# A change to a kernel

A Trainium2 kernel in raw Bass. Each change is traced through the code before it is run; then its result is given, and at the end why.

## The inputs

From the reference program:

~~~python
kernel_name = 'mk_metaformer_d1_conv_nchw256_r2_008c9d'
~~~

The reference program's inputs, by name, type and shape:

~~~text
x: float32 [4, 128, 32, 32]
L0_conv_qkv_cmp_w: float32 [128, 384]
L0_conv_qkv_cmp_b: float32 [384]
L0_conv_qkv_slc_w: float32 [128, 384]
L0_conv_qkv_slc_b: float32 [384]
L0_conv_cmpk_w1: float32 [2048, 256]
L0_conv_cmpk_b1: float32 [256]
L0_conv_cmpk_w2: float32 [256, 128]
L0_conv_cmpk_b2: float32 [128]
L0_conv_cmpv_w1: float32 [2048, 256]
L0_conv_cmpv_b1: float32 [256]
L0_conv_cmpv_w2: float32 [256, 128]
L0_conv_cmpv_b2: float32 [128]
L0_conv_pos_embed: float32 [1, 16, 128]
L0_conv_win_qkv_w: float32 [128, 384]
L0_conv_win_qkv_b: float32 [384]
L0_conv_win_proj_w: float32 [128, 128]
L0_conv_win_proj_b: float32 [128]
L0_conv_win_bias_table: float32 [169, 4]
L0_conv_proj_cmp_w: float32 [128, 128]
L0_conv_proj_cmp_b: float32 [128]
L0_conv_proj_slc_w: float32 [128, 128]
L0_conv_proj_slc_b: float32 [128]
L0_conv_gate_w1: float32 [128, 32]
L0_conv_gate_b1: float32 [32]
L0_conv_gate_w2: float32 [32, 3]
L0_conv_gate_b2: float32 [3]
L0_ffn_Wr: float32 [128, 8]
L0_ffn_br: float32 [8]
L0_ffn_ln_g: float32 [8, 128]
L0_ffn_ln_b: float32 [8, 128]
L0_ffn_W1: float32 [8, 128, 512]
L0_ffn_b1: float32 [8, 512]
L0_ffn_W2: float32 [8, 512, 128]
L0_ffn_b2: float32 [8, 128]
~~~

## The kernel

This version passes the check below. Parts that the changes do not touch are left out, as marked.

~~~python
import concourse.bass as bass
from concourse import mybir
import itertools
from contextlib import ExitStack
F32 = mybir.dt.float32
U32 = mybir.dt.uint32
ALU = mybir.AluOpType
ACT = mybir.ActivationFunctionType
AX = mybir.AxisListType
B, C, H, W = 4, 128, 32, 32
# ... lines 11 to 16 stand in the diff
NPOS = KS * KS
NBH = (H - KS) // 2 + 1
NB = NBH * NBH
M0, M1 = 128, NB - 128
# ... lines 21 to 26 left out
NQ = 4
# ... lines 28 to 40 left out
NRING = 3
PSLOT = 6
O_LAG = 6
# ... lines 44 to 52 left out
NTILE = [2 * len(g) * N // 128 + E - 1 for g in BATCH]
# ... lines 54 to 62 left out
TSTEP = 24
# ... lines 64 to 92 left out
ROW_GB, ROW_BR = ROW_STEP + TSTEP, ROW_STEP + TSTEP + 3
ROW_BASE1 = ROW_BR + E
NROW = ROW_BASE1 + E
def psum_plan():
    plan, uses = {}, [0] * 8
    def put(bank, name):
        plan[name] = (bank, uses[bank])
        uses[bank] += 1
    def around(banks):
        turn = itertools.cycle(banks)
        def fill(*names):
            for name in names:
                put(next(turn), name)
        return fill
    def scores(s, t, b):
        for k in range(2):
            put(2 * (t % 2) + k, f"S{s}{t}{'ab'[k]}@{b}")
    def turned(s, t, b):
        for k in range(2):
            put(4 + k, f"T{s}{t}{'ab'[k]}@{b}")
# ... lines 113 to 124 stand in the diff
                scores("c", t + 1, b)
            extra(*compressed_extras(b, t))
            if t >= NT + 1:
                put(0, f"SW{t - NT - 1}@{b}")
        extra = around((4, 5, 6, 7))
        if h < B:
            put(3, f"mk@{h}")
# ... lines 132 to 195 left out
    return ([f"fh{k}"] if 0 <= k - H_LAG < NALL else []) + [f"fx{k}"]
def compressed_extras(b, t):
# ... lines 198 to 207 stand in the diff
        names += [f"{n}@{prev}" for n in before_it.get(t, ())]
        names += [f"{n}@{b}" for n in late_head.get(t, ())]
    return names + [f"{n}@{b}" for n in own.get(t, ())]
# ... lines 211 to 220 left out
def build(nc, x, wqkv_c, wqkv_s, wqkv_w, w1k, w1v, w2k, w2v, gate_w1, gate_w2, projs, wr, fw1, fw2, fb1,
          fgb, fb2, bias_tab, cols_d, rows_d, ident_d, bias_d, before_d, pad_d, xs_d, z_d, t_d, out):
    plan, fills = psum_plan()
    with ExitStack() as ctx:
# ... lines 225 to 231 left out
        w1_sb = sb("w1_sb", [128, E * WPK])
# ... lines 233 to 238 left out
        gw2_sb = sb("gw2_sb", [128, NQ * 3])
# ... lines 240 to 242 left out
        before = sb("before", [128, 128])
# ... lines 244 to 246 left out
        rows = sb("rows", [128, NROW])
# ... lines 248 to 250 left out
        def col(name, p0=0, p1=128):
            return cols[p0:p1, COL[name]:COL[name] + 1]
        x_sb = sb("x_sb", [128, N])
# ... lines 254 to 270 left out
        hk = sb("hk", [128, 2, NB])
        hv = sb("hv", [128, 2, NB])
        r_gh = sb("r_gh", [128, N])
        gh = r_gh
# ... lines 275 to 277 left out
        b1k = sb("b1k", [128, 2])
# ... lines 279 to 287 left out
        PT = R[:, 0:2 * HEADS * PSLOT * 128].rearrange("p (a h n) -> p a h n", a=2, h=HEADS)
# ... lines 289 to 304 left out
        g_cmp, g_win = wx_room[:, 0:N], wx_room[:, N:2 * N]
# ... lines 306 to 339 left out
        mv = sb("mv", [128, NT, 2])
# ... lines 341 to 345 left out
        ge = sb("ge", [128, NT, 3])
# ... lines 347 to 378 left out
        w2_in, win_in, tail_in, ffn_in = sem("w2_in"), sem("win_in"), sem("tail_in"), sem("ffn_in")
# ... lines 380 to 384 left out
        xwin_ready = sem("xwin_ready")
# ... lines 386 to 394 left out
        xt_ready, xn_ready = sem("xt_ready"), sem("xn_ready")
# ... lines 396 to 409 left out
        def bank(name):
            k = plan[name][0]
            return ps[:, 512 * k:512 * k + 512]
        def filled(name):
            k, n = plan[name]
            return bank_full[k], n + 1
        def copied(name):
            k, n = plan[name]
            return bank_read[k], n + 2
        def full_sem(name):
            return bank_full[plan[name][0]]
        def read_sem(name):
            return bank_read[plan[name][0]]
# ... lines 423 to 439 left out
        def _(sp):
            sp.dma_start(x_sb[:, :], x[0, :, :]).then_inc(x_in, 16)
            sp.dma_start(ident[:, :], ident_d).then_inc(const_in, 16)
            sp.dma_start(cols[:, :], cols_d).then_inc(const_in, 16)
            sp.dma_start(rows[:, :], rows_d[0, :].partition_broadcast(128)).then_inc(const_in, 16)
# ... lines 445 to 451 left out
            sp.dma_start(w1k_sb, w1k.rearrange("(c s) n -> c s n", s=NPOS)).then_inc(wk_in, 16)
            sp.dma_start(w1v_sb, w1v.rearrange("(c s) n -> c s n", s=NPOS)).then_inc(wv_in, 16)
# ... lines 454 to 464 left out
            sp.dma_start(x_sb[:, :], x[1, :, :]).then_inc(x_in, 16)
            for b in range(B):
                if b + 2 < B:
                    sp.wait_ge(*filled(f"xt1@{b + 1}"))
                    sp.dma_start(x_sb[:, :], x[b + 2, :, :]).then_inc(x_in, 16)
# ... lines 470 to 472 left out
                for i in range(SEL_SP):
                    idx = sp.value_load(topc[0:1, i:i + 1], min_val=0, max_val=NBLK - 1)
                    sp.dma_start(xg[:, i, :], xblk[:, bass.ds(idx, 1), :].rearrange("p a s -> p (a s)")).then_inc(xg_in, 16)
                if b + 2 == B:
                    sp.wait_ge(*copied(f"mk@{b + 1}"))
                    sp.wait_ge(*copied(f"mv@{b + 1}"))
                    sp.dma_start(fw_sb[:, :, 0:HF], fw1.rearrange("e p n -> p e n")).then_inc(ffn_in, 16)
                    for c in range(HC):
                        sp.dma_start(fw_sb[:, :, W1X + C * c:W1X + C * c + C],
                                     fw2[:, C * c:C * c + C, :].rearrange("e p n -> p e n")).then_inc(ffn_in, 16)
                    sp.dma_start(fw_sb[:, :, O_B1:O_B1 + HC], fb1).then_inc(ffn_in, 16)
# ... lines 484 to 540 left out
        def _(pool):
# ... lines 542 to 545 left out
            gp.memset(gw2_sb[:, :], 0.0).then_inc(zeroed, 1)
# ... lines 547 to 549 left out
            for q in range(NQ):
                pool.dma_start(gw2_sb[GH * q:GH * q + GH, 3 * q:3 * q + 3], gate_w2).then_inc(win_in, 16)
# ... lines 552 to 555 left out
            def second_inverse_root(k, b):
                inverse_root(k)
                pool.wait_ge(rstd_ready, k + 1)
                gp.tensor_tensor(var2[:, 0, :], rstd[:, :], mv[:, :, 1], ALU.mult).then_inc(rstd2_step, 1)
# ... lines 560 to 562 left out
                gp.tensor_scalar(var2[:, 0, :], var2[:, 1, :], EPS_T, None, ALU.add).then_inc(rstd2_step, 1)
# ... lines 564 to 666 left out
        def _(act):
            sc = nc.scalar
            def copy_out(name, dst, src=None, bias=None, scale=1.0):
# ... lines 670 to 675 left out
                ins.then_inc(read_sem(name), 1)
            def image_by_tokens(h, i):
                copy_out(f"xt{i}@{h}", x_tok[h % 2][:, 4 * i:4 * i + 4, :].rearrange("p t c -> p (t c)"))
# ... lines 679 to 686 left out
            def router_input(b, i):
                copy_out(f"tt{i}@{b}", xtT[:, 512 * i:512 * i + 512])
            def window_queries(b, i):
                dst, n = wparts(qwT, i)
                copy_out(f"qw{i}@{b}", dst, bank(f"qw{i}@{b}")[:, 0:n], bias=col("bq_w"))
            def window_values(b, g):
# ... lines 693 to 699 left out
                last.then_inc(read_sem(name), 1)
            def window_keys(h, i):
                name = f"kw{i}@{h}"
                act.wait_ge(*filled(name))
                for k, (mask, bias) in enumerate((("even", "bk_we"), ("odd", "bk_wo"))):
                    dst, n = wparts(kbdw[:, k, :], i)
                    last = sc.activation(dst, bank(name)[:, 0:n], ACT.Identity, bias=col(bias), scale=col(mask))
                last.then_inc(read_sem(name), 1)
            def key_blocks(h):
                name = f"k2@{h}"
                act.wait_ge(*filled(name))
                act.wait_ge(zeroed, 5)
# ... lines 712 to 722 stand in the diff
                    last = sc.activation(hk[:, a, :], hk[:, a, :], ACT.Gelu, bias=b1k[:, a:a + 1])
                last.then_inc(hk_ready, 1)
            def gate_hidden(h):
                name = f"gh@{h}"
# ... lines 727 to 733 stand in the diff
                for h in range(HEADS):
                    name = f"S{s}{t}{'ab'[h // 2]}@{b}"
                    total = Z[:, t % NRING, h:h + 1] if s == "c" else Zs[:, t, h:h + 1]
                    last = sc.activation(Pb[t % NRING][:, h, 0:m], bank(name)[:, (h % 2) * m:(h % 2) * m + m], ACT.Exp,
                                         bias=nmx[:, t % NRING, h:h + 1], accum_out=total)
                    if h % 2:
                        last.then_inc(read_sem(name), 1)
            def second_chunk(b, s, t, m1):
                name = f"T{s}{t}b@{b}"
                act.wait_ge(*filled(name))
                dst = PT[0:m1, 1, :, 128 * (t % PSLOT):128 * (t % PSLOT) + 128]
                src = bank(name)[0:m1, :].rearrange("p (h n) -> p h n", h=HEADS)
                if s == "c":
                    sc.activation(dst, src, ACT.Copy, accum_out=impacc[0:m1, 1, t:t + 1]).then_inc(read_sem(name), 1)
                else:
                    sc.activation(dst, src, ACT.Copy).then_inc(read_sem(name), 1)
            def second_pay(b):
                act.wait_ge(xn_ready, b + 1)
                sc.activation(pay[:, 1, :, 0:C], pay[:, 0, :, 0:C], ACT.Copy).then_inc(pay2_ready, 1)
            def second_weight(b):
                act.wait_ge(ldif_ready, b + 1)
                sc.activation(ldif[:, 1, :], ldif[:, 0, :], ACT.Exp).then_inc(lexp_ready, 1)
            def opening():
# ... lines 757 to 763 left out
                for i in range(2):
                    queries(f"qc{i}@0", qT, i, 0)
# ... lines 766 to 775 stand in the diff
            def gates_by_rows(b):
                name = f"gb@{b}"
# ... lines 778 to 780 left out
            def compressed_tiles(b):
                h, prev = b + 1, b - 1
                for t in range(NT + F_LAG):
                    if t < NT:
                        exps(b, "c", t, NB)
                    if 0 <= t - C_LAG < NT:
                        second_chunk(b, "c", t - C_LAG, M1)
# ... lines 788 to 795 stand in the diff
                        for i in range(2):
                            router_input(prev, i)
                    if t == 3:
                        if h < B:
                            for i in range(2):
                                image_by_tokens(h, i)
                        if prev >= 0:
                            second_pay(prev)
# ... lines 804 to 813 stand in the diff
                            for i in range(2):
# ... lines 815 to 829 stand in the diff
                    if t == 10:
                        window_values(b, 2)
                        window_values(b, 3)
                        gates_by_channels(b, "gw", g_win)
            def window_stage(b):
                h = b + 1
                for g in range(NGRP + OW_LAG):
# ... lines 837 to 841 left out
                    if 0 <= g - PW_LAG < NGRP:
                        for p in pairs_of(g - PW_LAG):
# ... lines 844 to 846 left out
                            sc.activation(ptw[0:WTOK, p % 4, :, 0:np_],
                                          bank(name)[0:WTOK, :].rearrange("p (h n) -> p h n", h=HEADS)[:, :, 0:np_],
                                          ACT.Copy).then_inc(read_sem(name), 1)
                if h < B:
                    copy_out(f"mk@{h}", hk[:, :, :].rearrange("p a m -> p (a m)"), bank(f"mk@{h}")[:, 0:2 * NB])
            def selected_tiles(b):
                h = b + 1
                for t in range(NT + F_LAG):
# ... lines 855 to 860 left out
                    if t == O_LAG:
# ... lines 862 to 868 stand in the diff
                    if t == NT + 1 and h < B:
# ... lines 870 to 888 left out
            def expert_step(k):
# ... lines 890 to 897 left out
                for c in range(HC):
                    last = sc.activation(hT(n)[:, 128 * c:128 * c + 128], bank(f"fh{k}")[:, C * c:C * c + C], ACT.Gelu,
                                         bias=wx(n)[:, O_B1 + c:O_B1 + c + 1])
                last.then_inc(read_sem(f"fh{k}"), 1)
# ... lines 902 to 930 left out
        def _(dve):
# ... lines 932 to 950 left out
            def row_variances(eps):
# ... lines 952 to 955 left out
                ve.tensor_scalar(vpe[:, :], mv[:, :, 1], eps, None, ALU.add).then_inc(var_ready, 1)
# ... lines 957 to 963 left out
            def window_keys(h, i):
                name = f"kw{i}@{h}"
                dve.wait_ge(*filled(name))
                for k, mask in enumerate(("even", "odd")):
# ... lines 968 to 980 stand in the diff
            def gates(h):
                dve.wait_ge(gate_exp_ready, h + 1)
                link(ve.tensor_scalar(ge[:, :, :], ge[:, :, :], 1.0, None, ALU.add))
                ve.reciprocal(gtok[:, :, :], ge[:, :, :]).then_inc(gates_ready, 1)
                dve.wait_ge(gates_ready, h + 1)
# ... lines 986 to 993 left out
            def branch_output(b, s, i):
                name, scale = f"O{s}{i}@{b}", f"{'gc' if s == 'c' else 'zs'}{i}@{b}"
                dst, by = (ocT, g_cmp) if s == "c" else (osT, z_slc)
                dve.wait_ge(*copied(scale))
                dve.wait_ge(*filled(name))
                ve.tensor_tensor(dst[:, 512 * i:512 * i + 512], bank(name), by[:, 512 * i:512 * i + 512], ALU.mult)\
                  .then_inc(read_sem(name), 1)
# ... lines 1001 to 1015 left out
            def first_chunk(b, s, t):
                name = f"T{s}{t}a@{b}"
                dve.wait_ge(*filled(name))
                dst = PT[:, 0, :, 128 * (t % PSLOT):128 * (t % PSLOT) + 128]
                src = bank(name).rearrange("p (h n) -> p h n", h=HEADS)
                if s == "c":
                    ve.tensor_scalar(dst, src, 1.0, None, ALU.mult, ALU.add,
                                     accum_out=impacc[:, 0, t:t + 1]).then_inc(read_sem(name), 1)
                else:
                    ve.tensor_copy(dst, src).then_inc(read_sem(name), 1)
            def window_scores(b, g):
# ... lines 1027 to 1030 left out
                ve.scalar_tensor_tensor(
# ... lines 1032 to 1034 left out
                    op0=ALU.mult, op1=ALU.add).then_inc(read_sem(f"SW{g}@{b}"), 1)
# ... lines 1036 to 1046 left out
            def window_outputs(b, q):
# ... lines 1048 to 1057 left out
                last.then_inc(read_sem(name), 1)
            def top_blocks(b):
                name = f"imp@{b}"
                dve.wait_ge(*filled(name))
                ve.tensor_copy(imprun[0:1, 0, :], bank(name)[0:1, 0:NB]).then_inc(read_sem(name), 1)
# ... lines 1063 to 1097 left out
            def selected_values(b):
                flip(b, 1, "bv_s")
                ve.scalar_tensor_tensor(
                    out=vselT[:, :].rearrange("p (k i) -> p k i", i=NPOS), in0=kflip[:, :, 1, :],
                    scalar=col("m1"), in1=khalf[:, :, :], op0=ALU.mult, op1=ALU.add).then_inc(vselT_ready, 1)
            def image_half(b, j):
# ... lines 1104 to 1107 left out
                ve.tensor_tensor(t_tok[:, q, :].rearrange("p t c -> p (t c)"), bank(name),
                                 x_tok[b % 2][:, q, :].rearrange("p t c -> p (t c)"), ALU.add)\
                  .then_inc(read_sem(name), 1)
                dve.wait_ge(*copied(name))
                row_sums(t_tok, range(HT * j, HT * j + HT), t_ready if j and b + 1 < B else None)
            def router_logits(b):
                name = f"rt@{b}"
                dve.wait_ge(*filled(name))
                ve.tensor_tensor(lg[:, :, :], bank(name)[:, 0:NT * E].rearrange("p (t e) -> p t e", e=E),
                                 rows[:, ROW_BR:ROW_BR + E].unsqueeze(1).to_broadcast([128, NT, E]), ALU.add)\
                  .then_inc(read_sem(name), 1)
# ... lines 1119 to 1137 left out
            def router_counts(b):
# ... lines 1139 to 1147 left out
                ve.tensor_scalar(dest[:, :], dest[:, :], float(N), None, ALU.add).then_inc(dest_ready, 1)
            def ranks(b):
# ... lines 1150 to 1159 left out
                last.then_inc(read_sem(name), 1)
# ... lines 1161 to 1167 left out
            def payload(b):
                dve.wait_ge(xt_ready, b * 2 + 2)
# ... lines 1170 to 1175 left out
            def opening():
                for i in range(2):
                    dve.wait_ge(*copied(f"xt{i}@0"))
# ... lines 1179 to 1181 left out
                for i in range(2):
                    name = f"vc{i}@0"
                    dve.wait_ge(*filled(name))
                    ve.tensor_scalar(vcT[:, 16 * i:16 * i + 16, :].rearrange("p r c -> p (r c)"), bank(name),
                                     col("bv_c"), None, ALU.add).then_inc(read_sem(name), 1)
                window_keys(0, 0)
                window_keys(0, 2)
                dve.wait_ge(*filled("pb"))
                ve.tensor_copy(pos_rows, bank("pb")[:, 0:2 * C]).then_inc(read_sem("pb"), 1)
# ... lines 1191 to 1198 stand in the diff
                    if t < NT:
                        maxima(b, "c", t, NB)
                    if 1 <= t <= NT:
                        divide(b, t - 1)
                    if 0 <= t - C_LAG < NT:
# ... lines 1204 to 1216 stand in the diff
                            dve.wait_ge(*copied(f"xt{i}@{h}"))
                        row_sums(x_tok[h % 2])
# ... lines 1219 to 1222 left out
                    if t == 5 and h < B:
                        if prev >= 0:
                            dve.wait_ge(*filled(f"tt1@{prev}"))
# ... lines 1226 to 1231 stand in the diff
                        branch_output(b, "c", 0)
                    if t == 7 and prev >= 0:
# ... lines 1234 to 1240 left out
            def window_stage(b):
# ... lines 1242 to 1244 left out
                ve.tensor_reduce(impcol[0:M1, 1:2], impacc[0:M1, 1, :], AX.X, ALU.add).then_inc(impcol_ready, 1)
# ... lines 1246 to 1290 left out
            def step(ins):
# ... lines 1292 to 1305 left out
            def table_columns(q):
# ... lines 1307 to 1315 left out
                ve.tensor_tensor(tab[0:m, 1:2], tabf[0:m, 1:2], first, ALU.add).then_inc(tab_columns, 1)
            def table_rows(q):
                m, at_ = NTILE[q], NTILE[0] * q
# ... lines 1319 to 1323 left out
            def expert_step(k):
# ... lines 1325 to 1337 left out
                last.then_inc(read_sem(name), 1)
# ... lines 1339 to 1344 left out
            def result(b, halves):
                k = b % 2
                total = zz[k][0]
                for j in halves:
# ... lines 1349 to 1352 left out
                    ve.tensor_tensor(total[:, q], total[:, q], zz[k][1][:, q], ALU.add).then_inc(sum_half, 1)
                    dve.wait_ge(sum_half, 2 * b + j + 1)
                    ve.tensor_tensor(total[:, q], total[:, q], t_all[b][:, q], ALU.add).then_inc(sum_ready, 1)
# ... lines 1356 to 1403 left out
        def _(pe):
            mm, tr = nc.tensor.matmul, nc.tensor.transpose
            claimed = [0] * 8
            def claim(name):
                k, n = plan[name]
                assert n == claimed[k], (name, n, claimed[k])
                claimed[k] += 1
                pe.wait_ge(bank_read[k], n + 1)
            def transposes(name, srcs, k, m):
                claim(name)
                for j, src in enumerate(srcs):
                    last = tr(bank(name)[0:m, k * j:k * j + k], src, ident[0:k, 0:k])
                last.then_inc(full_sem(name), 1)
            def project(name, weights, rhs, n):
                claim(name)
# ... lines 1419 to 1428 stand in the diff
                    transposes(f"xh{i}@{h}", [xhat_tok[:, 4 * i + j, :] for j in range(4)], 128, 128)
            def block_projection(h, name, k):
# ... lines 1431 to 1433 left out
            def slc_queries(h):
                for i in range(2):
                    project(f"qs{i}@{h}", qkvs_sb[:, 0:C], pixels(i), 512)
            def gate_hidden(h):
# ... lines 1438 to 1442 left out
                last.then_inc(full_sem(name), 1)
            def window_projection(b, name, k, i):
                w0, nw = WPARTS[i]
                project(f"{name}{i}@{b}", qkvw_sb[:, C * k:C * k + C], xwin[:, w0:w0 + nw, 0:WTOK], nw * WTOK)
            def window_values(b, g):
# ... lines 1448 to 1453 left out
                last.then_inc(full_sem(name), 1)
            def key_layer(h, steps_):
                for step in steps_:
                    a, s = divmod(step, NPOS)
                    if step == 0:
                        for i in range(2):
                            pe.wait_ge(*copied(f"kc{i}@{h}"))
                        claim(f"mk@{h}")
                    r, c = divmod(s, KS)
                    last = mm(bank(f"mk@{h}")[:, NB * a:NB * a + NB], w1k_sb[:, s, C * a:C * a + C],
                              kcT[:, r:r + 2 * NBH - 1:2, c:c + 2 * NBH - 1:2],
                              start=(s == 0), stop=(s == NPOS - 1))
                    if step == 2 * NPOS - 1:
                        last.then_inc(full_sem(f"mk@{h}"), 1)
# ... lines 1468 to 1483 stand in the diff
                else:
                    pe.wait_ge(*copied(f"mk@{h}"))
                name = f"k2@{h}"
                claim(name)
# ... lines 1488 to 1503 stand in the diff
                        last = mm(bank(name)[0:m, C * i:C * i + C], hv[:, a, M0 * i:M0 * i + m], w2v_sb[:, a, :],
                                  start=(a == 0), stop=(a == 1))
                last.then_inc(full_sem(name), 1)
            def scores(b, s, t, m):
                q = qT if s == "c" else qTs
                for k in range(2):
# ... lines 1510 to 1512 left out
                    mm(bank(name)[:, 0:2 * m], q[p0:p0 + 64, 128 * t:128 * t + 128],
                       kbd[p0:p0 + 64, :, 0:m], start=True, stop=True).then_inc(full_sem(name), 1)
            def first_scores(h):
                pe.wait_ge(*copied(f"qc1@{h}"))
                pe.wait_ge(*copied(f"k2@{h}"))
# ... lines 1518 to 1526 left out
            def branch_output(b, s, i, chunks):
# ... lines 1528 to 1539 left out
                last.then_inc(full_sem(name), 1)
            def window_scores(b, g):
# ... lines 1542 to 1545 left out
                for i, p in enumerate(pairs_of(g)):
                    for j, w in enumerate(windows_of(p)):
                        for k in range(2):
# ... lines 1549 to 1552 left out
                            if i == len(pairs_of(g)) - 1 and j == len(windows_of(p)) - 1:
                                last.then_inc(wscore_half if k else full_sem(f"SW{g}@{b}"), 1)
            def window_turns(b, q):
                pe.wait_ge(wprob_ready, b * NGRP + q + 1)
                for i, p in enumerate(pairs_of(q)):
# ... lines 1558 to 1565 left out
                    last.then_inc(full_sem(name), 1)
            def window_outputs(b, q):
# ... lines 1568 to 1577 left out
                last.then_inc(full_sem(name), 1)
            def gates_by_channels(b, which, i):
                pe.wait_ge(gates_ready, b + 1)
                for j in range(2):
                    transposes(f"{which}{j}@{b}", [gtok[:, HT * j + t, i:i + 1].to_broadcast([128, 128]) for t in range(HT)], 128, 128)
# ... lines 1583 to 1587 left out
            def two_branches_by_tokens(b, j):
                if j == 0:
                    pe.wait_ge(*copied(f"gb@{b}"))
# ... lines 1591 to 1595 left out
                for t in range(HT):
                    for i, src in ((0, ocT), (2, owT)):
                        mm(bank(f"pj{j}@{b}")[:, C * t:C * t + C], src[:, 128 * (HT * j + t):128 * (HT * j + t) + 128],
                           proj_sb[:, i, :], start=False, stop=False)
            def third_branch_by_tokens(b, j):
                pe.wait_ge(*copied(f"Os{j}@{b}"))
                for t in range(HT):
# ... lines 1603 to 1612 stand in the diff
                name = f"rt@{b}"
                claim(name)
                pe.nop(nofuse=True)
                for t in range(NT):
                    last = mm(bank(name)[:, E * t:E * t + E], xtT[:, 128 * t:128 * t + 128], wr_sb[:, :],
                              start=True, stop=True)
                last.then_inc(full_sem(name), 1)
            def ranks(b):
                pe.wait_ge(picks_ready, b + 1)
                name = f"rk@{b}"
                claim(name)
                mm(bank(name)[:, 0:NT * E], before[:, :], picks[:, :, :], start=True, stop=False)
                last = mm(bank(name)[:, 0:NT * E], ones[:, :], cum[:, 0:NT, :], start=False, stop=True)
                if last_of_batch(b):
# ... lines 1627 to 1633 stand in the diff
                block_projection(0, "vc", 2)
                block_projection(0, "qc", 0)
                pe.wait_ge(win_in, 16 * (1 + NQ))
                gate_hidden(0)
                pe.wait_ge(xwin_ready, 1)
                for i in range(len(WPARTS)):
                    window_projection(0, "kw", 1, i)
# ... lines 1641 to 1647 left out
                last.then_inc(full_sem("pb"), 1)
                key_layer(0, range(2 * NPOS))
                pe.wait_ge(*copied("pb"))
                claim("pc")
                for a in range(2):
                    last = mm(bank("pc")[:, a:a + 1], pos_rows[:, C * a:C * a + C], col("quads"),
# ... lines 1654 to 1663 stand in the diff
                h, prev = b + 1, b - 1
                for t in range(NT + F_LAG):
                    if 0 <= t - T_LAG < NT:
                        turned_probabilities(b, "c", t - T_LAG, (M0, M1))
                    if t + 1 < NT:
                        scores(b, "c", t + 1, NB)
# ... lines 1670 to 1710 stand in the diff
                        if prev >= 0:
                            ranks(prev)
                    if t == 10:
                        window_values(b, 2)
                        window_values(b, 3)
                        gates_by_channels(b, "gw", 2)
                    if t >= NT + 1:
                        if t == NT + 1:
                            for i in range(len(WPARTS)):
                                pe.wait_ge(*copied(f"qw{i}@{b}"))
                                pe.wait_ge(*copied(f"kw{i}@{b}"))
                            pe.nop(nofuse=True)
                        window_scores(b, t - NT - 1)
            def window_stage(b):
# ... lines 1725 to 1731 left out
                mm(bank(name)[0:1, M0:NB], impcol[0:M1, 1:2], ident[0:M1, 0:M1], start=True, stop=True)\
                    .then_inc(full_sem(name), 1)
                branch_output(b, "c", 1, (M0, M1))
                for g in range(W_EARLY, NGRP + OW_LAG):
# ... lines 1736 to 1751 left out
                    if g == SEL_STEP:
# ... lines 1753 to 1760 left out
                        last.then_inc(full_sem(name), 1)
            def selected_tiles(b):
                h = b + 1
                for t in range(NT + F_LAG):
                    if 0 <= t - T_LAG < NT:
                        turned_probabilities(b, "s", t - T_LAG, (128, 128))
# ... lines 1767 to 1773 stand in the diff
                    if t == O_LAG + 1:
                        pe.wait_ge(*copied(f"vt@{b}"))
                        pe.nop(nofuse=True)
                        branch_output(b, "s", 0, (128, 128))
                    if t == O_LAG:
# ... lines 1779 to 1799 left out
            def table_rows(q):
# ... lines 1801 to 1806 left out
                last.then_inc(full_sem(f"tb{q}"), 1)
            def expert_step(k):
                n = k - H_LAG
                if 0 <= n < NALL:
# ... lines 1811 to 1817 left out
                    last.then_inc(full_sem(f"fh{k}"), 1)
# ... lines 1819 to 1836 left out
                last.then_inc(full_sem(name), 1)
# ... lines 1838 to 1841 left out
            def last_seam_and_experts(b):
                two_branches_by_tokens(b, 1)
                branch_output(b, "s", 1, (128, 128))
                expert_step(STEP_OS)
# ... lines 1846 to 1852 stand in the diff
                        ranks(b)
# ... lines 1854 to 1870 left out
def kernel(**inputs):
# ... lines 1872 to 1876 left out
    def put(name, v):
        v = v.reshape(-1)
        cols[:v.size, COL[name]] = v
# ... lines 1880 to 1883 left out
    for s, k in (("c", "cmp"), ("s", "slc"), ("w", "win")):
        bias = p[f"qkv_{k}_b" if s != "w" else "win_qkv_b"]
# ... lines 1886 to 1901 left out
    put("gate_b1", np.tile(p["gate_b1"], NQ))
# ... lines 1903 to 1912 left out
    rows = np.zeros((1, NROW), np.float32)
# ... lines 1914 to 1920 left out
    biases = np.zeros((HT, 3, HT, C), np.float32)
# ... lines 1922 to 1950 left out
~~~

## The check

Each version is built for the chip and then run in the instruction-level simulator with its race detector on. The run must end, and the outputs must be finite and agree with the reference within bounds. A version can fail by a data race, a semaphore race, a deadlock, NaN or inf, wrong values, a read of memory that it has not written, or a refusal by the build. The simulator fills memory that was never written with NaN and refuses most reads of bytes that still belong to an earlier tile. The race detector takes semaphore waits and drains, with what follows from them, as order. Queue order serves between TensorE's matmuls and transposes, except in the row-tile case below; on another engine it does not order a compute instruction's write after an earlier compute instruction's read, whatever the distance. It also counts as data races, when nothing orders them, two engines on one PSUM bank and 32-partition quadrant, reads included; two matmuls from different row tiles of one tiling mode into one bank and quadrant; and two Pool instructions in which different Q7 cores both read or both write the same 16 partitions, the cores being counted from each operand's start partition. A wait on an engine's compute instruction covers its earlier compute instructions. Most reads of SBUF or PSUM bytes last written under another tensor's name are refused, padding included.

## Change 1, to the kernel above

~~~diff
--- before.py
+++ after.py
@@ -11,6 +11,7 @@
 N = H * W
 NT = N // 128
 HT = NT // 2
+MW_SLOTS = 4
 HEADS, HD = 4, 32
 SCALE = HD ** -0.5
 KS = 4
@@ -113,12 +114,16 @@
     late = around((6, 0, 1, 2, 3, 7, 4, 5))
     every = around(range(8))
     every(*(f"{n}@0" for n in ("xt0", "xt1", "xh0", "xh1", "kc0", "kc1", "vc0", "vc1", "qc0", "qc1", "gh",
-                               "kw0", "kw1", "kw2")), "pb", "mk@0", "pc", "mv@0", "k2@0", "gv@0")
+                               "kw0", "kw1", "kw2")), "pb", "mk@0", "pc", "mv@0", "k2@0")
     scores("c", 0, 0)
     for b in range(B):
         h = b + 1
-        extra = around((6, 7))
+        put(6, f"mw@{b}")
         for t in range(NT + F_LAG):
+            if t == 0:
+                extra = around((7,))
+            if t == MW_SLOTS:
+                extra = around((7, 6))
             if 0 <= t - T_LAG < NT:
                 turned("c", t - T_LAG, b)
             if t + 1 < NT:
@@ -198,10 +203,10 @@
     h, prev = b + 1, b - 1
     following = {3: ("xt0", "xt1"), 6: ("xh0", "xh1"), 8: ("kc0", "kc1"), 9: ("vc0", "vc1")}
     before_it = {2: ("tt0", "tt1"), 3: ("rt",), 9: ("rk",)}
-    late_head = {0: ("gv", "kw0"), 1: ("kw1",), 4: ("kw2",)}
-    own = {1: ("vw0",), 4: ("gc0", "gc1"), 5: ("qs0", "qs1", "qw0"), 6: ("qw1",), 7: ("vw1", "qw2"),
-           8: ("gb",), 10: ("vw2", "vw3", "gw0", "gw1")}
-    names = [f"Oc0@{b}"] if t == O_LAG + 1 else []
+    late_head = {0: ("kw0",), 1: ("kw1",), 4: ("kw2",)}
+    own = {1: ("vw0",), 4: ("qs0", "qs1"), 5: ("gv", "qw0"), 6: ("gc0", "gc1"), 7: ("vw1", "qw1"),
+           8: ("gb", "qw2"), 10: ("vw2", "vw3", "gw0", "gw1")}
+    names = [f"Oc0@{b}"] if t == O_LAG + 1 else [f"gg@{b}"] if t == 0 else []
     if h < B:
         names += [f"{n}@{h}" for n in following.get(t, ())]
     if prev >= 0:
@@ -712,11 +717,16 @@
                 for k, (mask, bias) in enumerate((("even", "b2ke"), ("odd", "b2ko"))):
                     last = sc.activation(kbd[:, k, 0:NB], bank(name)[:, 0:NB], ACT.Identity, bias=col(bias), scale=col(mask))
                 last.then_inc(read_sem(name), 1)
-            def hidden_from_bank(name, dst, biases):
+            def hidden_keys_from_bank(h):
+                name = f"mk@{h}"
                 act.wait_ge(*filled(name))
                 for a in range(2):
-                    last = sc.activation(dst[:, a, :], bank(name)[:, NB * a:NB * a + NB], ACT.Gelu, bias=biases[a])
+                    last = sc.activation(hk[:, a, :], bank(name)[:, NB * a:NB * a + NB], ACT.Gelu, bias=b1k[:, a:a + 1])
                 last.then_inc(read_sem(name), 1)
+            def hidden_values(h, a):
+                name = f"{('mv', 'mw')[a]}@{h}"
+                act.wait_ge(*filled(name))
+                sc.activation(hv[:, a, :], bank(name)[:, 0:NB], ACT.Gelu, bias=col(f"b1v{a}")).then_inc(read_sem(name), 1)
             def hidden_keys_in_place(h):
                 act.wait_ge(*copied(f"mk@{h}"))
                 for a in range(2):
@@ -727,7 +737,7 @@
                 act.wait_ge(*filled(name))
                 sc.activation(gh[:, 0:QTOK], bank(name)[:, 0:QTOK], ACT.Gelu, bias=col("gate_b1")).then_inc(read_sem(name), 1)
             def gate_exp(h):
-                act.wait_ge(*copied(f"gv@{h}"))
+                act.wait_ge(*copied(f"gg@{h}"))
                 sc.activation(ge[:, :, :], ge[:, :, :], ACT.Exp, scale=-1.0).then_inc(gate_exp_ready, 1)
             def exps(b, s, t, m):
                 act.wait_ge(max_ready, b * 2 * NT + (NT if s == "s" else 0) + t + 1)
@@ -766,10 +776,9 @@
                 gate_hidden(0)
                 window_keys(0, 1)
                 act.wait_ge(*copied("pc"))
-                hidden_from_bank("mk@0", hk, [b1k[:, a:a + 1] for a in range(2)])
-                hidden_from_bank("mv@0", hv, [col(f"b1v{a}") for a in range(2)])
+                hidden_keys_from_bank(0)
+                hidden_values(0, 0)
                 key_blocks(0)
-                gate_exp(0)
             def gates_by_channels(b, which, dst):
                 for i in range(2):
                     copy_out(f"{which}{i}@{b}", dst[:, 512 * i:512 * i + 512])
@@ -788,8 +797,8 @@
                     if t == 0 and prev >= 0:
                         window_keys(b, 0)
                     if t == 1:
+                        gate_exp(b)
                         if prev >= 0:
-                            gate_exp(b)
                             window_keys(b, 1)
                         window_values(b, 0)
                     if t == 2 and prev >= 0:
@@ -804,10 +813,10 @@
                     if t == 4:
                         if prev >= 0:
                             window_keys(b, 2)
-                        gates_by_channels(b, "gc", g_cmp)
-                    if t == 5:
+                        hidden_values(b, 1)
                         for i in range(2):
                             queries(f"qs{i}@{b}", qTs, i, 1)
+                    if t == 5:
                         window_queries(b, 0)
                     if t == 6:
                         if h < B:
@@ -815,15 +824,16 @@
                                 pixels(h, i)
                         if prev >= 0:
                             second_weight(prev)
-                        window_queries(b, 1)
+                        gates_by_channels(b, "gc", g_cmp)
                     if t == 7:
                         window_values(b, 1)
-                        window_queries(b, 2)
+                        window_queries(b, 1)
                     if t == 8:
                         if h < B:
                             for i in range(2):
                                 block_keys(h, i)
                         gates_by_rows(b)
+                        window_queries(b, 2)
                     if t == 9 and h < B:
                         for i in range(2):
                             block_values(h, i)
@@ -862,7 +872,7 @@
                         selected_scales(b, 0)
                     if t == NT and h < B:
                         hidden_keys_in_place(h)
-                        hidden_from_bank(f"mv@{h}", hv, [col(f"b1v{a}") for a in range(2)])
+                        hidden_values(h, 0)
                         gate_hidden(h)
                     if t == NT + 1:
                         selected_scales(b, 1)
@@ -968,13 +978,17 @@
                     dst, n = wparts(kbdw[:, k, :], i)
                     last = ve.tensor_scalar(dst, bank(name)[:, 0:n], col("bk_w"), col(mask), ALU.add, ALU.mult)
                 last.then_inc(read_sem(name), 1)
-            def compressed_values_and_gates(h):
+            def gate_logits(h):
+                name = f"gg@{h}"
+                dve.wait_ge(*filled(name))
+                for j in range(NT // NQ):
+                    at_ = 3 * NQ * j
+                    last = ve.tensor_tensor(ge[:, j:NT:NT // NQ, :], bank(name)[:, at_:at_ + 3 * NQ].rearrange("p (q g) -> p q g", g=3),
+                                            rows[:, ROW_GB:ROW_GB + 3].unsqueeze(1).to_broadcast([128, NQ, 3]), ALU.add)
+                last.then_inc(read_sem(name), 1)
+            def compressed_values(h):
                 name = f"gv@{h}"
                 dve.wait_ge(*filled(name))
-                for j in range(NT // NQ):
-                    at_ = 2 * C + 3 * NQ * j
-                    ve.tensor_tensor(ge[:, j:NT:NT // NQ, :], bank(name)[:, at_:at_ + 3 * NQ].rearrange("p (q g) -> p q g", g=3),
-                                     rows[:, ROW_GB:ROW_GB + 3].unsqueeze(1).to_broadcast([128, NQ, 3]), ALU.add)
                 ve.tensor_tensor(v_sb[:, 0, :], bank(name)[:, 0:C], rows[:, ROW_B2V:ROW_B2V + C], ALU.add)
                 ve.tensor_tensor(v_sb[0:M1, 1, :], bank(name)[0:M1, C:2 * C], rows[0:M1, ROW_B2V:ROW_B2V + C],
                                  ALU.add).then_inc(read_sem(name), 1)
@@ -1191,8 +1205,6 @@
                 dve.wait_ge(*filled("pc"))
                 ve.tensor_tensor(b1k[:, :], bank("pc")[:, 0:2], cols[:, COL["b1k0"]:COL["b1k0"] + 2], ALU.add)\
                   .then_inc(read_sem("pc"), 1)
-                compressed_values_and_gates(0)
-                gates(0)
             def compressed_tiles(b):
                 h, prev = b + 1, b - 1
                 for t in range(NT + F_LAG):
@@ -1204,13 +1216,14 @@
                         first_chunk(b, "c", t - C_LAG)
                     if t == 0 and prev >= 0:
                         row_variances(EPS_T)
-                        compressed_values_and_gates(b)
                     if t == 1 and prev >= 0:
                         dve.wait_ge(*filled(f"xh1@{b}"))
                         normalised(2 * prev + 2, t_tok, xt_tok, xt_ready)
                     if t == 2 and prev >= 0:
                         payload(prev)
-                    if t == 3 and prev >= 0:
+                    if t == 0:
+                        gate_logits(b)
+                    if t == 3:
                         gates(b)
                     if t == 3 and h < B:
                         for i in range(2):
@@ -1226,6 +1239,8 @@
                         normalised(2 * b + 1, x_tok[h % 2], xhat_tok, xhat_tok_ready)
                     if t == 5 and prev >= 0:
                         router_maxima(prev)
+                    if t == 5:
+                        compressed_values(b)
                     if t == 6 and prev >= 0:
                         router_choices(prev)
                     if t == O_LAG + 1:
@@ -1419,10 +1434,9 @@
                 mm(bank(name)[:, 0:n], weights, rhs, start=True, stop=True).then_inc(full_sem(name), 1)
             def pixels(i):
                 return xhatT[:, 16 * i:16 * i + 16, :]
-            def image_by_tokens(h):
+            def image_by_tokens(h, i):
                 pe.wait_ge(x_in, h * 16 + 16)
-                for i in range(2):
-                    transposes(f"xt{i}@{h}", [x_sb[:, 512 * i + 128 * j:512 * i + 128 * j + 128] for j in range(4)], 128, 128)
+                transposes(f"xt{i}@{h}", [x_sb[:, 512 * i + 128 * j:512 * i + 128 * j + 128] for j in range(4)], 128, 128)
             def normalised_image(h):
                 for i in range(2):
                     pe.wait_ge(xhat_tok_ready, h * 2 + i + 1)
@@ -1468,16 +1482,21 @@
             def value_layer(h, steps_):
                 for step in steps_:
                     a, s = divmod(step, NPOS)
+                    name = f"{('mv', 'mw')[a]}@{h}"
                     if step == 0:
                         for i in range(2):
                             pe.wait_ge(*copied(f"vc{i}@{h}"))
-                        claim(f"mv@{h}")
+                    if s == 0:
+                        claim(name)
                     r, c = divmod(s, KS)
-                    last = mm(bank(f"mv@{h}")[:, NB * a:NB * a + NB],
+                    last = mm(bank(name)[:, 0:NB],
                               w1v_sb[:, s, C * a:C * a + C], vcT[:, r:r + 2 * NBH - 1:2, c:c + 2 * NBH - 1:2],
                               start=(s == 0), stop=(s == NPOS - 1))
-                    if step == 2 * NPOS - 1:
-                        last.then_inc(full_sem(f"mv@{h}"), 1)
+                    if s == NPOS - 1:
+                        last.then_inc(full_sem(name), 1)
+            def value_part(h, t, j):
+                at_ = NPOS + NPOS // MW_SLOTS * t + NPOS // MW_SLOTS // 2 * j
+                value_layer(h, range(at_, at_ + NPOS // MW_SLOTS // 2))
             def compressed_keys(h):
                 if h > 0:
                     pe.wait_ge(hk_ready, h)
@@ -1488,16 +1507,21 @@
                 for a in range(2):
                     last = mm(bank(name)[:, 0:NB], w2k_sb[:, a, :], hk[:, a, :], start=(a == 0), stop=(a == 1))
                 last.then_inc(full_sem(name), 1)
-            def compressed_values_and_gates(h):
-                name = f"gv@{h}"
+            def gate_logits(h):
+                name = f"gg@{h}"
                 pe.wait_ge(*copied(f"gh@{h}"))
                 claim(name)
                 pe.nop(nofuse=True)
                 for j in range(NT // NQ):
-                    at_ = 2 * C + 3 * NQ * j
-                    mm(bank(name)[:, at_:at_ + 3 * NQ], gh[:, 128 * j:128 * j + 128], gw2_sb[:, :],
-                       start=True, stop=True)
+                    at_ = 3 * NQ * j
+                    last = mm(bank(name)[:, at_:at_ + 3 * NQ], gh[:, 128 * j:128 * j + 128], gw2_sb[:, :],
+                              start=True, stop=True)
+                last.then_inc(full_sem(name), 1)
+            def compressed_values(h):
+                name = f"gv@{h}"
                 pe.wait_ge(*copied(f"mv@{h}"))
+                pe.wait_ge(*copied(f"mw@{h}"))
+                claim(name)
                 pe.nop(nofuse=True)
                 for i, m in enumerate((M0, M1)):
                     for a in range(2):
@@ -1603,10 +1627,9 @@
                     last = mm(bank(f"pj{j}@{b}")[:, C * t:C * t + C], osT[:, 128 * (HT * j + t):128 * (HT * j + t) + 128],
                               proj_sb[:, 1, :], start=False, stop=(t == HT - 1))
                 last.then_inc(full_sem(f"pj{j}@{b}"), 1)
-            def router_input(b):
-                for i in range(2):
-                    pe.wait_ge(xt_ready, b * 2 + i + 1)
-                    transposes(f"tt{i}@{b}", [xt_tok[:, 4 * i + j, :] for j in range(4)], 128, 128)
+            def router_input(b, i):
+                pe.wait_ge(xt_ready, b * 2 + i + 1)
+                transposes(f"tt{i}@{b}", [xt_tok[:, 4 * i + j, :] for j in range(4)], 128, 128)
             def router_logits(b):
                 for i in range(2):
                     pe.wait_ge(*copied(f"tt{i}@{b}"))
@@ -1627,7 +1650,8 @@
                     last = mm(bank(name)[:, NT * E:NT * E + E], ones[:, :], cum[:, NT, :], start=True, stop=True)
                 last.then_inc(full_sem(name), 1)
             def opening():
-                image_by_tokens(0)
+                for i in range(2):
+                    image_by_tokens(0, i)
                 normalised_image(0)
                 pe.wait_ge(proj_in, 32)
                 block_projection(0, "kc", 1)
@@ -1654,10 +1678,9 @@
                               start=True, stop=True)
                 last.then_inc(full_sem("pc"), 1)
                 pe.wait_ge(wv_in, 16)
-                value_layer(0, range(2 * NPOS))
+                value_layer(0, range(NPOS))
                 pe.wait_ge(w2_in, 32)
                 compressed_keys(0)
-                compressed_values_and_gates(0)
                 pe.wait_ge(tail_in, 80)
                 first_scores(0)
             def compressed_tiles(b):
@@ -1670,41 +1693,52 @@
                     if t == O_LAG + 1:
                         pe.wait_ge(*copied(f"gv@{b}"))
                         branch_output(b, "c", 0, (M0, M1))
-                    if t == 0 and prev >= 0:
-                        compressed_values_and_gates(b)
-                        pe.wait_ge(xwin_ready, b + 1)
-                        window_projection(b, "kw", 1, 0)
+                    if t == 0:
+                        gate_logits(b)
+                        value_part(b, t, 0)
+                        if prev >= 0:
+                            pe.wait_ge(xwin_ready, b + 1)
+                            window_projection(b, "kw", 1, 0)
+                        value_part(b, t, 1)
                     if t == 1:
                         if prev >= 0:
                             window_projection(b, "kw", 1, 1)
+                        value_part(b, t, 0)
+                        value_part(b, t, 1)
                         window_values(b, 0)
-                    if t == 2 and prev >= 0:
-                        router_input(prev)
+                    if t == 2:
+                        for i in range(2):
+                            if prev >= 0:
+                                router_input(prev, i)
+                            value_part(b, t, i)
                     if t == 3:
-                        if h < B:
-                            image_by_tokens(h)
+                        for i in range(2):
+                            if h < B:
+                                image_by_tokens(h, i)
+                            value_part(b, t, i)
                         if prev >= 0:
                             router_logits(prev)
                     if t == 4:
                         if prev >= 0:
                             window_projection(b, "kw", 1, 2)
-                        gates_by_channels(b, "gc", 0)
+                        slc_queries(b)
                     if t == 5:
-                        slc_queries(b)
+                        compressed_values(b)
                         window_projection(b, "qw", 0, 0)
                     if t == 6:
                         if h < B:
                             for i in range(2):
                                 pe.wait_ge(*copied(f"qs{i}@{b}"))
                             normalised_image(h)
-                        window_projection(b, "qw", 0, 1)
+                        gates_by_channels(b, "gc", 0)
                     if t == 7:
                         window_values(b, 1)
-                        window_projection(b, "qw", 0, 2)
+                        window_projection(b, "qw", 0, 1)
                     if t == 8:
                         if h < B:
                             block_projection(h, "kc", 1)
                         gates_by_rows(b)
+                        window_projection(b, "qw", 0, 2)
                     if t == 9:
                         if h < B:
                             block_projection(h, "vc", 2)
@@ -1767,7 +1801,7 @@
                     if t + 1 < NT:
                         scores(b, "s", t + 1, 256)
                     if t < NT and h < B:
-                        value_layer(h, range(4 * t, 4 * t + 4))
+                        value_layer(h, range(2 * t, 2 * t + 2))
                     if t == T_LAG - 1:
                         pe.wait_ge(vselT_ready, b + 1)
                         transposes(f"vt@{b}", [vselT[:, 128 * a:128 * a + 128] for a in range(2)], 128, 128)
@@ -1846,7 +1880,8 @@
                 third_branch_by_tokens(b, 1)
                 for k in range(STEP_OS + 1, NSTEP):
                     if k == STEP_TT:
-                        router_input(b)
+                        for i in range(2):
+                            router_input(b, i)
                     if k == STEP_RT:
                         router_logits(b)
                     if k == STEP_RK:
~~~

### Trace

1. Hunks in order:
- Constants: `MW_SLOTS = 4`.
- Plan: drops `gv@0` from the opening, puts `mw@b` on bank 6, and runs extras on bank 7 alone for t=0..3, then 7,6.
- Extras: new `gg`; `gv`, `gc`, `qs`, `qw1`, `qw2` move.
- ACT: the hidden-layer helper splits. `hv[:,0]` comes from `mv`, `hv[:,1]` from `mw`. `gate_exp` goes to t=1; `qs` and `gc` move.
- DVE: gate logits separate from compressed values (`ge`, `v_sb`); `gates` now also runs for b=0 at t=3.
- PE: per-half transposes; `value_layer` uses two names, `mv` and `mw`; `value_part`; the `gg` and `gv` matmuls split.
- Selected tiles: two value steps per tile instead of four.
- SP: no hunk. Its waits on `mk` and `mv` are unchanged.

2. Do the PE claims keep the plan's order, as `assert n == claimed[k]` demands? For b>=1 the plan gives:
- t0 `gg`, `kw0`
- t1 `kw1`, `vw0`
- t2 `tt0`, `tt1`
- t3 `xt0`, `xt1`, `rt`
- t4 `kw2`, `qs0`, `qs1`
- t5 `gv`, `qw0`
- t6 `xh0`, `xh1`, `gc0`, `gc1`
- t7 `Oc0`, `vw1`, `qw1`
- t8 `kc0`, `kc1`, `gb`, `qw2`

The PE code claims in the same order. `mw@b` is alone on bank 6 until t=4 and is claimed at t=0. From t4 the banks run `kw2` 7, `qs0` 6, `qs1` 7, `gv` 6, `qw0` 7. The orders agree.

3. Are the value steps complete? NPOS=16. The selected loop runs `range(2*t, 2*t+2)`: t=0 gives 0,1; t=7 gives 14,15, so a=0 is complete and `mv` is signalled at s=15. `value_part` starts at 16+4t+2j: (0,0) gives 16,17; (1,1) gives 22,23; (3,1) gives 30,31. Each half has one `start` and one `stop` under its own name. NB=225 fp32 is 900 bytes, within one 2 KiB bank, and interleaved `gg`, `kw`, `tt` and `xt` writes are on bank 7, the `T` transposes on banks 4 and 5. The Trainium skill's PSUM page says a first matmul clears bits over its own bank only, so `mw` keeps its sum.

4. Can the single extra bank at t=0..3 deadlock? At t=0 PE's `kw0` claim needs DVE's read of `gg`, which follows `maxima(b,"c",0)` on scores already issued. At t=1 `vw0` needs ACT's `kw1` copy. That follows `gate_exp(b)`, which needs only DVE's t=0 `gg` read. At t=2 `tt1` needs ACT's `tt0` copy, behind exps 2, whose scores PE issued at t=1. At t=3 `xt1` needs ACT's `xt0` copy, behind exps 3, whose scores were issued at t=2. At t=4 `qs0` on bank 6 (b>=1) needs ACT to read `mw`, and `hidden_values(b, 1)` precedes `queries` there. For b=0, `qs1` has bank 6 and the same order holds. No cycle appears in the printed lines.

5. Are `hv`, `v_sb` and `ge` ordered? `compressed_values` on PE waits `copied(mv)` and `copied(mw)` before reading both halves of `hv`. ACT's next write of `hv[:,0]` waits `filled(mv@h)`, incremented by a PE matmul issued after the `gv` matmuls; the same holds for `mw`. Matmuls complete in program order per the Trainium skill's TensorE page, so write-after-read is closed. `v_sb` is written at DVE t=5 and PE waits `copied(gv@b)` at t=7. `ge` goes DVE, `copied(gg)`, ACT exp, `gate_exp_ready`, DVE; the next logits follow the wait on `gates_ready`.

6. Are the moved gates ready? ACT copies `gc` at t=6. DVE's compressed output at t=7 waits `copied(gc0)`. PE's gate transpose at t=6 waits `gates_ready`, raised at DVE t=3. This closes. `vcT` is now read until t=3 of stage b; ACT overwrites it at t=9 after `filled(vc..@h)`, and that matmul is issued behind the reads. Also closed.

7. Which other engine relied on `mv@h` as the end of the value layer? `value_part` keeps reading `w1v_sb[:, s, C:2C]` in the compressed stage. SP, at b=2 (`b + 2 == B`), has:
`sp.wait_ge(*copied(f"mk@{b + 1}"))`
`sp.wait_ge(*copied(f"mv@{b + 1}"))`
`sp.dma_start(fw_sb[:, :, 0:HF], ...)`, then the `fw2` and bias loads.
In the old code `mv@3` was filled at step 31, after the last read of `w1k_sb` and `w1v_sb`. Those two waits therefore released convolution weights for expert weights.

8. Is `fw_sb` really the same storage? The view definitions are omitted. The printed allocation is `w1_sb = sb("w1_sb", [128, E * WPK])`, sized by experts times a packed expert, while `w1k_sb` and `w1v_sb` take 16*256 columns each, 8192 together. An expert pack holds HF, HC*C and biases; with eight experts at about 1032 columns this is the same size. Waiting precisely for `mk@3` and `mv@3`, neither of which concerns expert data, has no other evident purpose. The overlap is an inference, but a strong one.

9. Running the last image: in selected_tiles(2) PE performs steps 0..15 for h=3, the last one increments full for `mv@3`, and ACT's `hidden_values(3, 0)` at t=8 reads it. `copied(mv@3)` is then met and SP can issue the expert loads. PE has still to run steps 16..31 in compressed_tiles(3), t=0..3, reading `w1v_sb[:, 0..15, 128:256]`. SP does not wait on `mw@3`. PE has no wait on `ffn_in` there, and such a wait would not protect old weights anyway. The DMA write and the matmul read are unordered. If the write lands first, the values would be wrong too, yet the detector reports the missing order itself.

10. Plan, claims, deadlock and new PSUM access all close. The remaining fault is the early release of the first-layer value weights: `copied(mv@3)` now covers only half of their reads. The forecast is a data race between SP's expert-weight DMA and PE's second-half value matmuls, ahead of any value comparison.

Verdict before the run: it fails with a data race (chance of passing: 6 in 100).

### Result

The version failed with a data race.

~~~text
RaceCondition: Single-core race (core 0)
READ(w1_sb) without proper synchronization with prior op WRITE(w1_sb) that updates ffn_in to 16, but this READ only waited on ffn_in >= 0. The prior op is SDMA packets on HWDGE queue of SP (qSPDynamicHW) engines 0,1,2,3,4,5,6,7,8,9,10,11,12,13,14,15 (#50 on engine 0).
Prior Instruction I-479 :  SP DMACopy wait:S[bank_read6]>=58 out=[dt.float32@w1_sb_set:[[8240, 128], [1030, 8], [1, 512]]] in=[dt.float32@fw1_set:[[512, 128], [65536, 8], [1, 512]]] queue=qSPDynamicHW mode=Copy oob_is_err=True cce_op=AluOpType.bypass single_packet=False ant_dge_precooked=True  update:S[ffn_in]+=16
Current Instruction I-12800 :  PE Matmult wait:S[bank_read6]>=59 out=[dt.float32@ps_set+3072:[[4096, 128], [1, 225]]] in=[dt.float32@r_vc_set:[[1024, 128], [64, 15], [2, 15]], dt.float32@w1_sb_set+4224:[[8240, 128], [1, 128]]] start_tensor_calc=True stop_tensor_calc=False tile_size=(128, 128) tile_position=(0, 0) 
~~~

## Trying a fix

Step 9 found this: the SP write I-479 is the `fw1` load behind `copied(mv@3)`, `bank_read6>=58`; the read I-12800 is step 16, claiming `mw@3` at `>=59`, with weights at `w1_sb_set+4224`. SP must wait for the copy of `mw@3`, which follows the last weight read.

~~~diff
--- before.py
+++ after.py
@@ -481,5 +481,5 @@
                 if b + 2 == B:
                     sp.wait_ge(*copied(f"mk@{b + 1}"))
-                    sp.wait_ge(*copied(f"mv@{b + 1}"))
+                    sp.wait_ge(*copied(f"mw@{b + 1}"))
                     sp.dma_start(fw_sb[:, :, 0:HF], fw1.rearrange("e p n -> p e n")).then_inc(ffn_in, 16)
                     for c in range(HC):
~~~

ACT's read of `mw@3` follows step 31, and matmuls complete in order, so all convolution weight reads precede the loads. SP now stands until `t == 4` of the last compressed stage; a left-out SP transfer needed before that would deadlock. The later gathers of image 3 need scores from after that point, so they do not. Images 0 to 2 already ran the other moved lines, which makes a hidden second fault less likely. Chance of passing: 85 in 100.

The patched version passed the check.

The patch cures the fault: the run confirms that the wait on `mw@3` orders the expert loads after the weight reads, and that the deadlock feared from a left-out SP transfer does not occur. In exchange, SP can issue the loads only after ACT's read of `mw@3` at `t == 4` of `compressed_tiles(3)`. The printed lines show no other place to mend. The patched version was not run on a chip.

## Why change 1 failed

The rule comes from the stated check: the race detector takes semaphore waits and drains, with what follows from them, as order, and nothing of that kind ordered SP's DMA write after PE's reads of the same bytes. The message names the write as the prior operation, which is the reverse of the intended order; a wait by PE on `ffn_in` would therefore only make it read expert weights. Before the change, `mv@3` was filled at step 31, so its copy came after every convolution-weight read. No wait on the end of steps 16 to 31 replaced it. A chip could meet the same fault: the Trainium skill's overview calls unsynchronised access to one memory a real hazard. Second-half products for the last image could use expert weights (not run).

The trace in hindsight. The forecast was right. Steps 7 and 9 decided it, and both hold.

Step 8 sized an expert pack from left-out lines, "at about 1032 columns this is the same size" as 8192. The message prints 8 blocks of 1030 and a row of 8240, which is 48 columns more than 8192. The overlap that it inferred is nevertheless confirmed, because both accesses name `w1_sb`.

The patched version changes only SP's wait, so its pass also supports the claim order and the absence of deadlock traced in steps 2 and 4.

To carry over. When work that ended in one signal is split and part of it moves to a later stage under a new name, check every wait on the old name, especially one in another engine that releases the operands' storage to a DMA.
